# Audio tower: bidirectional state-space scan, routed experts, windowed attention, top-k layers

A Trainium2 kernel in raw Bass, and a series of changes to it. Each change is traced through the code, then its result is given.

Each batch passes through three stages, and `run` keeps three batches in flight: stage 1 of batch `b`, stage 2 of `b - 1` and stage 3 of `b - 2`. Every compute engine merges its three stage generators in the fixed order of its digit string, so each engine has one instruction stream. Stage 1 does the convolution and the chunked bidirectional scan in `xs`, stage 2 the routed experts and windowed attention, and stage 3 the top-k layers. SP loads the input, spreads the decays through `rows_d` into the four `ab` buffers and stores the output. Semaphores from `COUNTS`, whose wait values `Signal` computes for each batch, order the per-batch traffic between engines through SBUF and the three PSUM tensors.

## The inputs

The reference program's inputs, by name, type and shape:

~~~text
x: float32 [32, 80000]
L0_attn_fwd_Win: float32 [548, 128]
L0_attn_fwd_convw: float32 [288, 4]
L0_attn_fwd_convb: float32 [288]
L0_attn_fwd_dtbias: float32 [4]
L0_attn_fwd_Alog: float32 [4]
L0_attn_fwd_D: float32 [4]
L0_attn_fwd_normw: float32 [256]
L0_attn_fwd_Wout: float32 [128, 256]
L0_attn_bwd_Win: float32 [548, 128]
L0_attn_bwd_convw: float32 [288, 4]
L0_attn_bwd_convb: float32 [288]
L0_attn_bwd_dtbias: float32 [4]
L0_attn_bwd_Alog: float32 [4]
L0_attn_bwd_D: float32 [4]
L0_attn_bwd_normw: float32 [256]
L0_attn_bwd_Wout: float32 [128, 256]
L0_attn_proj_W: float32 [128, 256]
L0_attn_proj_b: float32 [128]
L0_attn_ln_g: float32 [128]
L0_attn_ln_b: float32 [128]
L0_ffn_gate_w: float32 [128, 8]
L0_ffn_gate_b: float32 [8]
L0_ffn_w1: float32 [8, 128, 512]
L0_ffn_b1: float32 [8, 512]
L0_ffn_w2: float32 [8, 512, 128]
L0_ffn_b2: float32 [8, 128]
L1_attn_Wq: float32 [128, 128]
L1_attn_Wk: float32 [128, 128]
L1_attn_bk: float32 [128]
L1_attn_Wv: float32 [128, 128]
L1_attn_pos: float32 [16, 8]
L1_ffn_input_patterns: float32 [512, 128]
L1_ffn_process_input_weights: float32 [256, 512]
L1_ffn_process_values: float32 [256, 64]
L1_ffn_output_input_weights: float32 [512, 64]
L1_ffn_output_patterns: float32 [512, 128]
~~~

## The kernel

This version passes the check below. Parts that the changes do not touch are left out, as marked.

~~~python
from contextlib import ExitStack
import numpy as np
import concourse.bass as bass
from concourse import mybir
ALU = mybir.AluOpType
ACT = mybir.ActivationFunctionType
F32 = mybir.dt.float32
U32 = mybir.dt.uint32
AX = mybir.AxisListType
P = 128
HOP = 128
L = 626
REAL = 625
TILES = 5
W = TILES * P
NS = 16
NH = 4
HD = 64
CH = 6
Q = 105
S = CH * Q
WIN = NS + Q
SC = Q + 1
SE = SC + NS
RING = 4
PAD = 20
UW = PAD + W + 4
TAPS = 4
BC = 48
CW = 2 * P + BC
E = 8
BATCHES = E * TILES // 4
KB = 4
AW = 8
TAIL = AW - 1
NI, NP_, NO = 512, 256, 512
K1, K2, K3 = 64, 128, 64
EPS = 1e-5
GONE = -3.0e38
HQ = S // 2
HALF_UNITS = 20
DA_UNIT = 8
DA_AT = 352
LAYOUT = [
# ... lines 45 to 52 left out
SETUP = [("wconv", 2 * CW), ("convw", 2 * TAPS * CW), ("wout", 4 * P), ("projT", 2 * P)]
AT, COLS, SETUP_COLS = {}, 0, 0
# ... lines 55 to 60 left out
COUNTS = dict(
    x_in=32, xT_ps=1, xT_sb=1, h_ps=1, h_sb=1, var1=3, rstd1=3, u_done=1, uT_ps=1, u_sb=1,
    dt_ps=1, dt_arg=3, dt_act=3, dA_ps=1, dA_sb=1, dA_out=16, ab0=48, ab1=48, ab2=48, ab3=48, proj_ps=HALF_UNITS, proj_sb=HALF_UNITS,
    scanned=12, mix_ps=12, m_done=12, y_ps=12, y_tmp=12, y_gated=2, pad_zero=1, y_sq=2,
    o_ps=1, ub=1, r_norm=1, attn_scaled=2, h1_done=1,
    var2=3, rstd2=3, u2_done=1, u2T_ps=1, u2T_sb=1, gate_ps=1, gate_arg=1, gate_exp=1,
    gate_done=1, gT_ps=1, gT_sb=1, b2_ps=1, acc_done=BATCHES + 1, hid_ps=2 * E * KB, hid_sb=2 * E * KB, exp_ps=BATCHES,
    u3_done=1, u3T_ps=1, u3T_sb=1, qkv_ps=6, qkv_sb=6, lg_max=1, lg_done=1, lg_exp=1, den_tree=2, den_done=1, weighted=1, val_tree=4, att_done=1,
    attT_ps=1, h3_done=1, u4_done=1, u4T_ps=1, u4T_sb=1,
    h3_kept=1, a1_ps=5, a1_sb=5, sel1=5, s1T_ps=5, s1T_sb=5, a2_ps=5, a2_sb=5, top2=5, e2=5, sel2=5,
    wT_ps=5, wT_sb=5, agg_ps=5, agg_sb=5, a3_ps=5, a3_sb=5, sel3=5, oT_ps=5, oT_sb=5, fin_ps=5, out_sb=5, out_dma=32,
)
PE_ORDER = ("13333322321222222222222323223223222232322222222322222222233232222222222222222223222222222222222323233333"
            "31232322222213111333111111111111111111111111111111111111131111111111111111111111111111111113111111111111"
            "11311331311233233")
ACT_ORDER = ("33331222222232322122222222222222322322232222232223222232222222222222222222222322222222233333332222222222"
             "22222222222222222222222222222222233322222222222222223333333313232222223331311111111211111111111111111111"
             "11111111111111111111311111311131332")
DVE_ORDER = ("23332323323333332333323333323332333233333323333333323333233333233123233333321311133333323132311111111111"
             "1211111113111133333331221333")
POOL_ORDER = ("332112222222221112111")
def merged(order, *stages):
    for digit in order:
        stage = stages[int(digit) - 1]
        if stage is not None:
            next(stage, None)
def last_expert(i):
    return (4 * i + 3) // TILES
class Signal:
    def __init__(self, sem, per):
        self.s, self.per = sem, per
    def __call__(self, b, k):
        return b * self.per + (k + 1)
def audio_tower(nc, NB, consts_d, setup_d, x_d, out_d, rows_d):
    ctx = ExitStack()
    with ctx:
        def sb(name, shape, dt=F32):
            return ctx.enter_context(nc.sbuf_tensor(name, shape, dt))
        def ps(name, n):
            return ctx.enter_context(nc.psum_tensor(name, [P, n], F32))
        G = {n: Signal(ctx.enter_context(nc.semaphore(n)), c) for n, c in COUNTS.items()}
        weights_in = ctx.enter_context(nc.semaphore("weights_in"))
        setup_done = ctx.enter_context(nc.semaphore("setup_done"))
        fused_ps = ctx.enter_context(nc.semaphore("fused_ps"))
        link1, link2, link3 = (ctx.enter_context(nc.semaphore(f"link{i + 1}")) for i in range(3))
        alog_held = ctx.enter_context(nc.semaphore("alog_held"))
        a_exp = ctx.enter_context(nc.semaphore("a_exp"))
        pool_setup = ctx.enter_context(nc.semaphore("pool_setup"))
        cst = sb("cst", [P, COLS])
        hid = sb("hid", [P, 2, KB, W])
        def c(name, rows=P):
            at, n = AT[name]
            return cst[0:rows, at:at + n]
        def staged(name):
            at, n = AT[name]
            return hid[:].rearrange("p a j w -> p (a j w)")[:, at:at + n]
        ident = c("ident")
        wconv = sb("wconv_s", [P, 2, TAPS, CW])
        nega = c("alog")
        fused = sb("fused", [P, 4, P])
        skip = sb("skip", [P, 4, P])
        zero1 = sb("zero1", [P, 1, 1])
        tick = sb("tick", [P, 1])
        tick_pool = sb("tick_pool", [P, 1])
        mhalf = sb("mhalf", [P, 10])
        x_sb = sb("x_sb", [P, TILES, P])
        h = sb("h", [P, TILES, P])
        stats = [sb(f"stats{i}", [P, TILES, 6]) for i in range(2)]
        mv = [sb(f"mv{i}", [P, TILES, 2]) for i in range(2)]
        nmean = [sb(f"nmean{i}", [P, TILES]) for i in range(2)]
        vare = [sb(f"vare{i}", [P, 10]) for i in range(2)]
        rstd = [sb(f"rstd{i}", [P, 10]) for i in range(2)]
        u = sb("u", [P, TILES, P])
        xT = u[:].rearrange("p t d -> p (t d)")
        ub = sb("ub_t", [P, TILES, P])
        u_fm = sb("u_fm", [P, 2, UW])
        dtw = sb("dtw", [WIN, 5, 2 * CH * NH])
        dts = sb("dts", [WIN, 2 * CH, NH])
        dtA_wide = sb("dtA", [WIN, P])
        dtA = dtA_wide[:, 0:2 * CH * NH]
        dAT = sb("dAT", [2 * CH * NH, SE])
        ab = [sb(f"ab{i}", [WIN, NH, SE]) for i in range(RING)]
        xs_all = sb("xs", [P, 2, 2, CH + 1, WIN])
        xs4 = xs_all[:].rearrange("p d g c t -> p d g (c t)")
        states = xs_all[:].rearrange("p d g c t -> p (d g) c t")[:, :, :, 0:NS]
        zs4 = sb("zs", [P, 2, 2, W])[:]
        xs, zs, ysq = [xs4[:, d] for d in range(2)], [zs4[:, d, :, 0:S] for d in range(2)], [zs4[:, d] for d in range(2)]
        Bw = [sb(f"Bw{d}", [NS, CH, WIN]) for d in range(2)]
        Cs = [sb(f"Cs{d}", [NS, CH, WIN]) for d in range(2)]
        Mt = [sb(f"Mt{d}", [WIN, NH, WIN]) for d in range(2)]
        Xw = [sb(f"Xw{d}", [WIN, NH, HD]) for d in range(2)]
        yg = sb("yg", [P, 4, W])
        h2 = sb("h2", [P, TILES, P])
        un = sb("un", [P, TILES, P])
        uT = sb("uT", [P, W])
        lgt = sb("lgt", [P, 6, TILES, E])
        top8 = sb("top8", [P, TILES, E])
# ... lines 158 to 171 left out
        best = sb("best", [P, TILES, 8])
        nmax = sb("nmax", [P, TILES])
        rsum = sb("rsum", [P, TILES])
        work = sb("work", [P, 2, NI])
        m8 = sb("m8", [P, 3, 8])
        selT = sb("selT", [P, 4 * P])
        aggT = sb("aggT", [HD, P])
        pS, pM, pD = ps("pS", 3 * 512), ps("pM", 3 * 512), ps("pD", 2 * 512)
        B0, B1, B2 = 0, 512, 1024
        def tok(t):
            return slice(t * P, (t + 1) * P)
        def tap(d, i, lo, n):
            at = PAD + lo + i - (TAPS - 1)
            return u_fm[:, d, at:at + n]
        def step_window(d, ch):
            at = PAD + ch * Q - NS
            return u_fm[:, d, at:at + WIN]
        def weights_of(d, unit):
            if unit < 3:
                lo, n = ((2 * P, BC), (0, P), (P, P))[unit]
                return [(wconv[:, d, i, lo:lo + n], i) for i in range(TAPS)]
            z = c("wz").rearrange("p (d g n) -> p d g n", d=2, g=2)
            return [(z[:, d, unit - 3, :], TAPS - 1)]
        block = ctx.enter_context(nc.Block())
        @block.sync
        def _(sp):
# ... lines 198 to 200 left out
            for lo, hi in zip(cuts, cuts[1:]):
                sp.dma_start(cst[:, lo:hi], consts_d[:, lo:hi]).then_inc(weights_in, 16)
            sp.dma_start(hid[:].rearrange("p a j w -> p (a j w)")[:, 0:SETUP_COLS], setup_d[:, :]).then_inc(weights_in, 16)
            sp.wait_ge(pool_setup, 1)
            def load(b):
                sp.wait_ge(G["xT_ps"].s, G["xT_ps"](b, 0))
                xb = x_d[bass.ds(b, 1), :, :]
                sp.dma_start(x_sb[:, 0:4, :], xb[:, 0:4 * P, :].rearrange("o (t p) d -> p (o t) d", p=P)).then_inc(G["x_in"].s, 16)
                sp.dma_start(x_sb[0:REAL - 4 * P, 4, :], xb[:, 4 * P:REAL, :].rearrange("o p d -> p (o d)")).then_inc(G["x_in"].s, 16)
            def store(b):
                sp.wait_ge(G["out_sb"].s, G["out_sb"](b, TILES))
                o = out_d[bass.ds(b, 1), :, :]
                sp.dma_start(o[:, 0:4 * P, :].rearrange("o (t p) d -> p (o t) d", p=P), hk[:, 0:4, :]).then_inc(G["out_dma"].s, 16)
                sp.dma_start(o[:, 4 * P:L, :].rearrange("o p d -> p (o d)"), hk[0:L - 4 * P, 4, :]).then_inc(G["out_dma"].s, 16)
            def spread_decays(b):
                sp.wait_ge(G["dA_sb"].s, G["dA_sb"](b, 1))
                sp.wait_ge(G["scanned"].s, G["scanned"](b, 0))
                sp.dma_start(rows_d.rearrange("k (h t) -> (k h) t", h=NH), dAT[:]).then_inc(G["dA_out"].s, 16)
                sp.wait_ge(G["dA_out"].s, G["dA_out"](b, 16))
                for k in range(2 * CH):
                    ch, d = divmod(k, 2)
                    at = d * CH + ch
                    sp.wait_ge(G["m_done"].s, G["m_done"](b, max(k + 1 - RING, 0)))
                    sp.dma_start(ab[k % RING][:].rearrange("p h t -> p (h t)"),
                                 rows_d[at:at + 1, :].broadcast_to((WIN, NH * SE))).then_inc(G[f"ab{k % RING}"].s, 16)
            for b in range(3):
                load(b)
                spread_decays(b)
            with sp.Fori(3, NB) as b:
                load(b)
                store(b - 3)
                spread_decays(b)
            for b in range(NB - 3, NB):
                store(b)
            sp.wait_ge(G["out_dma"].s, NB * 32 + 1)
        def first(b):
            return isinstance(b, int) and b == 0
        def run(engine, order, stage1, stage2, stage3):
            merged(order, stage1(engine, 0), None, None)
            merged(order, stage1(engine, 1), stage2(engine, 0), None)
            with engine.Fori(2, NB) as b:
                merged(order, stage1(engine, b), stage2(engine, b - 1), stage3(engine, b - 2))
            merged(order, None, stage2(engine, NB - 1), stage3(engine, NB - 2))
            merged(order, None, None, stage3(engine, NB - 1))
        def normalized(pool, i, k, b, dst, src):
            var, rs = G[f"var{i + 1}"], G[f"rstd{i + 1}"]
            pool.wait_ge(var.s, var(b, k))
            nc.gpsimd.tensor_tensor(rstd[i][:, 0:TILES], vare[i][:, 0:TILES], mhalf[:, 0:TILES], ALU.pow).then_inc(rs.s, 1)
            pool.wait_ge(rs.s, rs(b, k))
            nc.gpsimd.tensor_tensor(tick_pool[:], zero1[:, 0, :], zero1[:, 0, :], ALU.add)
            for t in range(TILES):
                last = nc.gpsimd.tensor_scalar(dst[:, t, :], src[:, t, :], nmean[i][:, t:t + 1], rstd[i][:, t:t + 1], ALU.add, ALU.mult)
            return last
        def pool_stage1(pool, b):
# ... lines 255 to 257 left out
            pool.wait_ge(G["r_norm"].s, G["r_norm"](b, 0))
            nc.gpsimd.tensor_tensor(ub[:], u[:], c("projb").unsqueeze(1).broadcast_to((P, TILES, P)), ALU.add).then_inc(G["ub"].s, 1)
            yield
            for d in range(2):
# ... lines 262 to 265 left out
                pool.wait_ge(G["y_tmp"].s, G["y_tmp"](b, 11 + d))
                pool.wait_ge(G["proj_sb"].s, G["proj_sb"](b, HALF_UNITS))
                for g in range(2):
                    for c0, c1, n in ((0, CH - 1, Q), (CH - 1, CH, L - (CH - 1) * Q)):
                        dst = yg[:, 2 * d + g, :] if d == 0 else yg[:, 2 * d + g, L - 1::-1]
                        last = nc.gpsimd.tensor_tensor(dst[:, c0 * Q:c0 * Q + (c1 - c0) * n].rearrange("p (c t) -> p c t", t=n),
                                                       xs_all[:, d, g, c0:c1, NS:NS + n],
                                                       zs[d][:, g, c0 * Q:c0 * Q + (c1 - c0) * n].rearrange("p (c t) -> p c t", t=n), ALU.mult)
                last.then_inc(G["y_gated"].s, 1)
            nc.gpsimd.memset(states, 0.0).then_inc(G["pad_zero"].s, 1)
            yield
            pool.wait_ge(G["var1"].s, G["var1"](b, 2))
            nc.gpsimd.tensor_tensor(rstd[0][:], vare[0][:], mhalf[:], ALU.pow).then_inc(G["rstd1"].s, 1)
            yield
            normalized(pool, 0, 3, b, u, ub).then_inc(G["r_norm"].s, 1)
            pool.wait_ge(G["r_norm"].s, G["r_norm"](b, 1))
            nc.gpsimd.tensor_tensor(u[:], u[:], c("lng").unsqueeze(1).broadcast_to((P, TILES, P)), ALU.mult).then_inc(G["attn_scaled"].s, 1)
            yield
            pool.wait_ge(G["attn_scaled"].s, G["attn_scaled"](b, 1))
            nc.gpsimd.tensor_tensor(u[:], u[:], c("lnb").unsqueeze(1).broadcast_to((P, TILES, P)), ALU.add).then_inc(G["attn_scaled"].s, 1)
            yield
            pool.wait_ge(G["attn_scaled"].s, G["attn_scaled"](b, 2))
            nc.gpsimd.tensor_tensor(h[:], h[:], u[:], ALU.add).then_inc(G["h1_done"].s, 1)
        def pool_stage2(pool, b):
            pool.wait_ge(G["u4T_ps"].s, G["u4T_ps"](b, 0))
            normalized(pool, 1, 1, b, un, h).then_inc(G["u2_done"].s, 1)
            yield
            normalized(pool, 1, 2, b, un, h2).then_inc(G["u3_done"].s, 1)
            yield
            pool.wait_ge(G["lg_max"].s, G["lg_max"](b, 1))
            nc.gpsimd.tensor_tensor(lg, lg, red[:, 0:1, :].broadcast_to((P, AW, W)), ALU.subtract).then_inc(G["lg_done"].s, 1)
            yield
            pool.wait_ge(G["lg_exp"].s, G["lg_exp"](b, 1))
            nc.gpsimd.tensor_tensor(red, lg[:, 0:4, :], lg[:, 4:8, :], ALU.add).then_inc(G["den_tree"].s, 1)
            yield
            pool.wait_ge(G["den_tree"].s, G["den_tree"](b, 1))
            nc.gpsimd.tensor_tensor(red[:, 0:2, :], red[:, 0:2, :], red[:, 2:4, :], ALU.add).then_inc(G["den_tree"].s, 1)
            yield
            pool.wait_ge(G["den_tree"].s, G["den_tree"](b, 2))
            nc.gpsimd.tensor_tensor(red[:, 0, :], red[:, 0, :], red[:, 1, :], ALU.add).then_inc(G["den_done"].s, 1)
            yield
            pool.wait_ge(G["den_done"].s, G["den_done"](b, 1))
            for w in range(AW // 2, AW):
                last = nc.gpsimd.tensor_tensor(lg[:, w, :], lg[:, w, :], v[:, w:w + W], ALU.mult)
            last.then_inc(G["val_tree"].s, 1)
            for j, n in enumerate((4, 2, 1)):
                yield
                if j == 0:
                    pool.wait_ge(G["weighted"].s, G["weighted"](b, 1))
                pool.wait_ge(G["val_tree"].s, G["val_tree"](b, j + 1))
                nc.gpsimd.tensor_tensor(lg[:, 0:n, :], lg[:, 0:n, :], lg[:, n:2 * n, :], ALU.add).then_inc(G["val_tree"].s, 1)
            yield
            normalized(pool, 1, 3, b, un, h2).then_inc(G["u4_done"].s, 1)
        def pool_stage3(pool, b):
            pool.wait_ge(G["h3_done"].s, G["h3_done"](b, 1))
            pool.wait_ge(G["out_dma"].s, G["out_dma"](b, 0))
            nc.gpsimd.tensor_tensor(hk[:], h2[:], zero1[:].broadcast_to((P, TILES, P)), ALU.add).then_inc(G["h3_kept"].s, 1)
            yield
        @block.gpsimd
        def _(pool):
            nc.gpsimd.memset(x_sb[:, 4, :], 0.0)
            nc.gpsimd.memset(u_fm[:], 0.0)
            nc.gpsimd.memset(zero1[:], 0.0)
            nc.gpsimd.memset(mhalf[:], -0.5)
            nc.gpsimd.memset(dtA_wide[:], 0.0)
            nc.gpsimd.memset(dAT[:, 0:1], 0.0)
            nc.gpsimd.memset(dAT[:, SC:SE], 1.0)
            nc.gpsimd.memset(states, 0.0)
            nc.gpsimd.memset(yg[:, :, L:W], 0.0)
            nc.gpsimd.memset(q[:, W:], 0.0)
            nc.gpsimd.memset(v[:, W:], 0.0).then_inc(pool_setup, 1)
            run(pool, POOL_ORDER, pool_stage1, pool_stage2, pool_stage3)
        def pe_stage1(pe, b):
            pe.wait_ge(G["x_in"].s, G["x_in"](b, 32))
            pe.wait_ge(G["r_norm"].s, G["r_norm"](b, 0))
            for t in range(TILES):
                last = nc.tensor.transpose(pS[:, tok(t)], x_sb[:, t, :], ident)
            last.then_inc(G["xT_ps"].s, 1)
            yield
            pe.wait_ge(G["xT_sb"].s, G["xT_sb"](b, 1))
            for t in range(TILES):
# ... lines 347 to 361 left out
            for n in range(HALF_UNITS):
# ... lines 363 to 369 left out
                if n == DA_UNIT:
                    pe.wait_ge(G["dt_act"].s, G["dt_act"](b, 3))
                    at = 512 * (n % 3) + DA_AT
                    nc.tensor.transpose(pS[:, at:at + WIN], dtA_wide[:], ident[0:WIN, 0:WIN]).then_inc(G["dA_ps"].s, 1)
                blocks = weights_of(d, unit)
                rows = BC if unit == 0 else P
                for j, (wt, i) in enumerate(blocks):
                    last = nc.tensor.matmul(pS[0:rows, 512 * (n % 3):512 * (n % 3) + HQ], wt, tap(d, i, half * HQ, HQ),
                                            start=(j == 0), stop=(j == len(blocks) - 1))
                last.then_inc(G["proj_ps"].s, 1)
            def mix(k):
                ch, d = divmod(k, 2)
                at = B1 * (k % 2)
                yield
                if k >= 2:
                    pe.wait_ge(G["m_done"].s, G["m_done"](b, k - 1))
                nc.tensor.matmul(pS[0:WIN, at:at + WIN], Bw[d][:, ch, :], Cs[d][:, ch, :], start=True, stop=True)
                yield
                if k >= 2:
                    pe.wait_ge(G["y_tmp"].s, G["y_tmp"](b, k - 1))
                elif k == 0:
                    pe.wait_ge(G["pad_zero"].s, G["pad_zero"](b, 0))
                for g in range(2):
                    last = nc.tensor.transpose(pS[0:WIN, at + P + g * P:at + P + (g + 1) * P], xs[d][:, g, ch * WIN:(ch + 1) * WIN], ident)
                last.then_inc(G["mix_ps"].s, 1)
            def combine(k):
                ch, d = divmod(k, 2)
                yield
                if k:
                    pe.wait_ge(G["y_tmp"].s, G["y_tmp"](b, k))
                for g in range(2):
                    nc.tensor.matmul(pS[:, B2 + g * WIN:B2 + (g + 1) * WIN], skip[:, 2 * d + g, :], xs[d][:, g, NS + ch * WIN:NS + (ch + 1) * WIN],
                                     start=(g == 0), stop=False)
                yield
                pe.wait_ge(G["m_done"].s, G["m_done"](b, k + 1))
                for hh in range(NH):
                    g, r = divmod(hh, 2)
                    last = nc.tensor.matmul(pS[r * HD:(r + 1) * HD, B2 + g * WIN:B2 + (g + 1) * WIN], Xw[d][:, hh, :], Mt[d][:, hh, :],
                                            start=False, stop=(g == 1))
                last.then_inc(G["y_ps"].s, 1)
# ... lines 410 to 434 left out
        def pe_stage2(pe, b):
# ... lines 436 to 458 left out
            def up(n):
                e, j = divmod(n // 2, KB)
                yield
                if n == 0:
                    pe.wait_ge(G["acc_done"].s, G["acc_done"](b, 1))
                if n >= 2:
                    pe.wait_ge(G["hid_sb"].s, G["hid_sb"](b, n - 1))
                lo = W // 2 * (n % 2)
                nc.tensor.matmul(pM[:, 512 * (n % 2):512 * (n % 2) + W // 2], w1[:, e, j * P:(j + 1) * P], uT[:, lo:lo + W // 2],
                                 start=True, stop=True).then_inc(G["hid_ps"].s, 1)
            def down(i):
                yield
                pe.wait_ge(G["acc_done"].s, G["acc_done"](b, i + 1))
                pe.wait_ge(G["hid_sb"].s, G["hid_sb"](b, 8 * (last_expert(i) + 1)))
                for m in range(4 * i, 4 * i + 4):
                    e, t = divmod(m, TILES)
                    for j in range(KB):
                        last = nc.tensor.matmul(pM[:, B2 + P * (m % 4):B2 + P * (m % 4 + 1)], hid[:, e % 2, j, tok(t)], w2[:, e, j, :],
                                                start=(j == 0), stop=(j == KB - 1))
                last.then_inc(G["exp_ps"].s, 1)
# ... lines 479 to 493 left out
            for n in range(6):
# ... lines 495 to 498 left out
                nc.tensor.matmul(pM[:, 512 * (n % 3):512 * (n % 3) + W // 2], c(("wq", "wk", "wv")[n // 2]), uT[:, lo:lo + W // 2],
                                 start=True, stop=True).then_inc(G["qkv_ps"].s, 1)
            yield
            pe.wait_ge(G["att_done"].s, G["att_done"](b, 1))
# ... lines 503 to 510 left out
        def pe_stage3(pe, b):
            pe.wait_ge(G["u4T_sb"].s, G["u4T_sb"](b, 1))
            pe.wait_ge(G["out_sb"].s, G["out_sb"](b, 0))
            for t in range(TILES):
# ... lines 515 to 517 left out
                at = 512 * (t % 2)
                nc.tensor.matmul(pD[:, at:at + NI], u4T[:, tok(t)], c("ipT"), start=True, stop=True).then_inc(G["a1_ps"].s, 1)
            for t in range(TILES):
                yield
# ... lines 522 to 535 left out
            for t in range(TILES):
# ... lines 537 to 552 left out
                pe.wait_ge(G["agg_sb"].s, G["agg_sb"](b, t + 1))
                nc.tensor.matmul(pD[:, 0:NO], aggT[:], c("owT", HD), start=True, stop=True).then_inc(G["a3_ps"].s, 1)
            for t in range(TILES):
                yield
# ... lines 557 to 571 left out
        def _(pe):
            pe.wait_ge(weights_in, 80)
            pe.wait_ge(pool_setup, 1)
            wo = staged("wout").rearrange("p (k i) -> p k i", k=4)
            pj = staged("projT").rearrange("p (d m) -> p d m", d=2)
            for k in range(4):
                last = nc.tensor.matmul(pS[:, k * P:(k + 1) * P], wo[:, k, :], pj[:, k // 2, :], start=True, stop=True)
            last.then_inc(fused_ps, 1)
            pe.wait_ge(setup_done, 1)
            run(pe, PE_ORDER, pe_stage1, pe_stage2, pe_stage3)
        def act_stage1(act, b):
            act.wait_ge(G["xT_ps"].s, G["xT_ps"](b, 1))
            act.wait_ge(G["h1_done"].s, G["h1_done"](b, 0))
            nc.scalar.copy(xT, pS[:, 0:W]).then_inc(G["xT_sb"].s, 1)
            yield
            act.wait_ge(G["h_ps"].s, G["h_ps"](b, 1))
            if not first(b):
                act.wait_ge(G["acc_done"].s, G["acc_done"](b - 1, 1))
            nc.scalar.copy(h[:].rearrange("p t d -> p (t d)"), pS[:, 0:W]).then_inc(G["h_sb"].s, 1)
            yield
            act.wait_ge(G["uT_ps"].s, G["uT_ps"](b, 1))
            nc.scalar.copy(u_fm[:, 0, PAD:PAD + W], pS[:, 0:W])
            nc.scalar.copy(u_fm[:, 1, PAD + L - 1:PAD + L - 1 - W:-1], pS[:, 0:W]).then_inc(G["u_sb"].s, 1)
            yield
            act.preload_act_table_set("natural_log_exp_and_others")
            act.wait_ge(G["dt_arg"].s, G["dt_arg"](b, 1))
            nc.scalar.activation(dtw[:, 1, :], dtw[:, 1, :], ACT.Exp, scale=-1.0).then_inc(G["dt_act"].s, 1)
            yield
            act.wait_ge(G["dt_arg"].s, G["dt_arg"](b, 2))
            nc.scalar.activation(dtw[:, 3, :], dtw[:, 2, :], ACT.Ln).then_inc(G["dt_act"].s, 1)
            yield
            act.wait_ge(G["dt_arg"].s, G["dt_arg"](b, 3))
            nc.scalar.activation(dtA[:], dtA[:], ACT.Exp, scale=2.0 ** 20).then_inc(G["dt_act"].s, 1)
            cb = c("convb").rearrange("p (d k) -> p d k", d=2)
            for n in range(HALF_UNITS):
                yield
                d, unit, half = n // 10, n % 10 // 2, n % 2
                px = pS[:, 512 * (n % 3):512 * (n % 3) + HQ]
                lo = half * HQ
                yield
                act.wait_ge(G["proj_ps"].s, G["proj_ps"](b, n + 1))
                if n == DA_UNIT:
                    at = 512 * (n % 3) + DA_AT
                    nc.scalar.copy(dAT[:, 1:SC], pS[0:2 * CH * NH, at + NS:at + WIN]).then_inc(G["dA_sb"].s, 1)
                if unit == 0:
                    nc.scalar.activation(Bw[d][:, half * CH // 2:(half + 1) * CH // 2, NS:WIN], px[0:NS].rearrange("p (c t) -> p c t", c=CH // 2),
                                         ACT.Silu, bias=cb[0:NS, d, 2:3])
                    last = nc.scalar.activation(Cs[d][:, half * CH // 2:(half + 1) * CH // 2, 0:Q], px[32:32 + NS].rearrange("p (c t) -> p c t", c=CH // 2),
                                                ACT.Silu, bias=cb[32:32 + NS, d, 2:3])
                elif unit < 3:
                    last = nc.scalar.activation(xs_all[:, d, unit - 1, half * CH // 2:(half + 1) * CH // 2, NS:WIN], px.rearrange("p (c t) -> p c t", c=CH // 2),
                                                ACT.Silu, bias=cb[:, d, unit - 1:unit])
                else:
                    last = nc.scalar.activation(zs[d][:, unit - 3, lo:lo + HQ], px, ACT.Silu)
                last.then_inc(G["proj_sb"].s, 1)
            for k in range(2 * CH):
                yield
                ch, d = divmod(k, 2)
                act.wait_ge(G["y_ps"].s, G["y_ps"](b, k + 1))
                nc.scalar.copy(xs[d][:, :, NS + ch * WIN:NS + (ch + 1) * WIN], pS[:, B2:B2 + 2 * WIN].rearrange("p (g t) -> p g t", g=2)).then_inc(G["y_tmp"].s, 1)
            yield
            for d in range(2):
                yield
                act.wait_ge(G["y_gated"].s, G["y_gated"](b, d + 1))
                nc.scalar.square(ysq[d], yg[:, 2 * d:2 * d + 2]).then_inc(G["y_sq"].s, 1)
        def act_stage2(act, b):
            act.wait_ge(G["u2T_ps"].s, G["u2T_ps"](b, 1))
            nc.scalar.copy(uT[:], pM[:, 0:W]).then_inc(G["u2T_sb"].s, 1)
            yield
            act.preload_act_table_set("natural_log_exp_and_others")
# ... lines 642 to 644 left out
            act.wait_ge(G["gT_ps"].s, G["gT_ps"](b, 1))
            nc.scalar.copy(gT, pM[0:E, 0:W]).then_inc(G["gT_sb"].s, 1)
            for n in range(2 * E * KB):
                yield
# ... lines 649 to 657 left out
            act.wait_ge(G["u3T_ps"].s, G["u3T_ps"](b, 1))
            nc.scalar.copy(uT[:], pM[:, 0:W]).then_inc(G["u3T_sb"].s, 1)
            for n in range(6):
                lo = W // 2 * (n % 2)
# ... lines 662 to 666 left out
                else:
                    nc.scalar.copy((q, None, v)[n // 2][:, lo:lo + W // 2], px).then_inc(G["qkv_sb"].s, 1)
            yield
            act.wait_ge(G["lg_done"].s, G["lg_done"](b, 1))
            nc.scalar.activation(lg, lg, ACT.Exp).then_inc(G["lg_exp"].s, 1)
            yield
            act.wait_ge(G["u4T_ps"].s, G["u4T_ps"](b, 1))
            nc.scalar.copy(u4T[:], pM[:, 0:W]).then_inc(G["u4T_sb"].s, 1)
        def act_stage3(act, b):
            for t in range(TILES):
                yield
                act.wait_ge(G["a1_ps"].s, G["a1_ps"](b, t + 1))
                at = 512 * (t % 2)
                nc.scalar.activation(a1[:, t, :], pD[:, at:at + NI], ACT.Gelu).then_inc(G["a1_sb"].s, 1)
            for t in range(TILES):
                yield
# ... lines 683 to 685 left out
                act.wait_ge(G["a2_ps"].s, G["a2_ps"](b, t + 1))
                nc.scalar.activation(a2[:, t, :], pD[:, 512:512 + NP_], ACT.Gelu).then_inc(G["a2_sb"].s, 1)
            yield
            for t in range(TILES):
# ... lines 690 to 692 left out
            for t in range(TILES):
# ... lines 694 to 700 left out
                act.wait_ge(G["a3_ps"].s, G["a3_ps"](b, t + 1))
                nc.scalar.activation(a1[:, t, :], pD[:, 0:NO], ACT.Gelu, scale=rsum[:, t:t + 1]).then_inc(G["a3_sb"].s, 1)
            for t in range(TILES):
                yield
# ... lines 705 to 707 left out
        def _(act):
            act.wait_ge(weights_in, 80)
            act.wait_ge(pool_setup, 1)
            act.wait_ge(alog_held, 1)
            nc.scalar.activation(nega[:], nega[:], ACT.Exp).then_inc(a_exp, 1)
            for d in range(2):
                for ch in range(CH):
                    nc.scalar.copy(Bw[d][:, ch, 0:NS], ident[0:NS, 0:NS])
                    last = nc.scalar.copy(Cs[d][:, ch, Q:WIN], ident[0:NS, 0:NS])
            last.then_inc(a_exp, 1)
            run(act, ACT_ORDER, act_stage1, act_stage2, act_stage3)
        def linker(dve, sem):
            n = [0]
            def link(ins, lag=0):
                n[0] += 1
                ins.then_inc(sem, 1)
                if n[0] > lag:
                    dve.wait_ge(sem, n[0] - lag)
            return link
        def moments(link, i, src, var):
            for t in range(TILES):
                last = nc.vector.bn_stats(stats[i][:, t, :], src[:, t, :])
            link(last)
            for t in range(TILES):
                last = nc.vector.bn_aggr(mv[i][:, t, :], stats[i][:, t, :])
            link(last)
            nc.vector.tensor_scalar(nmean[i][:], mv[i][:, :, 0], -1.0, None, ALU.mult)
            nc.vector.tensor_scalar(vare[i][:, 0:TILES], mv[i][:, :, 1], EPS, None, ALU.add).then_inc(var.s, 1)
        def dve_stage1(dve, b):
# ... lines 737 to 741 left out
            ND = 2 * CH * NH
# ... lines 743 to 760 left out
            def scan(k):
                yield
                arrived = G[f"ab{k % RING}"]
                dve.wait_ge(arrived.s, arrived(b, 16 * (k // RING + 1)))
                decays = ab[k % RING][:].rearrange("p h t -> p (h t)")
                nc.vector.tensor_tensor_scan(decays, decays, c("scan_src", WIN), 0.0, ALU.mult, ALU.add).then_inc(G["scanned"].s, 1)
            def weigh(k):
                ch, d = divmod(k, 2)
                at = B1 * (k % 2)
                yield
                dve.wait_ge(G["mix_ps"].s, G["mix_ps"](b, k + 1))
                nc.vector.tensor_tensor(Xw[d][:], pS[0:WIN, at + P:at + 3 * P].rearrange("p (h e) -> p h e", h=NH),
                                        dts[:, d * CH + ch, :].unsqueeze(2).broadcast_to((WIN, NH, HD)), ALU.mult)
                dve.wait_ge(G["scanned"].s, G["scanned"](b, k + 1))
                nc.vector.tensor_tensor(Mt[d][:], ab[k % RING][:, :, 1:SE],
                                        pS[0:WIN, at:at + WIN].unsqueeze(1).broadcast_to((WIN, NH, WIN)), ALU.mult).then_inc(G["m_done"].s, 1)
# ... lines 777 to 794 left out
        def dve_stage2(dve, b):
# ... lines 796 to 818 left out
            for j in range(2):
                link(nc.vector.tensor_tensor(lgt[:, 4 + j], c("iota8").unsqueeze(1).broadcast_to(wide),
                                             lgt[:, 3, :, j:j + 1].broadcast_to(wide), ALU.is_equal))
                link(nc.vector.tensor_tensor(lgt[:, 4 + j], lgt[:, 4 + j], top8[:, :, j:j + 1].broadcast_to(wide), ALU.mult))
            nc.vector.tensor_tensor(gate[:], lgt[:, 4], lgt[:, 5], ALU.add).then_inc(G["gate_done"].s, 1)
            yield
            dve.wait_ge(G["b2_ps"].s, G["b2_ps"](b, 1))
            dve.wait_ge(G["h3_kept"].s, G["h3_kept"](b, 0))
            nc.vector.tensor_tensor(h2[:].rearrange("p t d -> p (t d)"), h[:].rearrange("p t d -> p (t d)"), pM[:, 0:W],
                                    ALU.add).then_inc(G["acc_done"].s, 1)
            for i in range(BATCHES):
                yield
# ... lines 831 to 848 left out
            link(nc.vector.tensor_tensor(red[:, 0:2, :], red[:, 0:2, :], red[:, 2:4, :], ALU.max))
            nc.vector.tensor_tensor(red[:, 0, :], red[:, 0, :], red[:, 1, :], ALU.max).then_inc(G["lg_max"].s, 1)
            yield
            dve.wait_ge(G["den_tree"].s, G["den_tree"](b, 1))
            for w in range(AW // 2):
                last = nc.vector.tensor_tensor(lg[:, w, :], lg[:, w, :], v[:, w:w + W], ALU.mult)
# ... lines 855 to 858 left out
            yield
            dve.wait_ge(G["val_tree"].s, G["val_tree"](b, 4))
            nc.vector.tensor_tensor(att[:], lg[:, 0, :], red[:, 1, :], ALU.mult).then_inc(G["att_done"].s, 1)
            yield
            dve.wait_ge(G["attT_ps"].s, G["attT_ps"](b, 1))
            nc.vector.tensor_tensor(h2[:].rearrange("p t d -> p (t d)"), h2[:].rearrange("p t d -> p (t d)"), pM[:, 0:W],
                                    ALU.add).then_inc(G["h3_done"].s, 1)
            yield
            dve.wait_ge(G["h3_done"].s, G["h3_done"](b, 1))
            moments(link, 1, h2, G["var2"])
            dve.sem_clear(link2)
        def dve_stage3(dve, b):
            link = linker(dve, link3)
            def places(spare):
                return [work[:, 0, :], work[:, 1, :], a2[:, spare:spare + 2, :].rearrange("p t n -> p (t n)")]
            def take_top(tiles, src, k, work, firsts=None):
                nc.vector.memset(tick[:], 0.0)
                for r in range(k // 8):
# ... lines 877 to 884 left out
                    if r == 0 and firsts is not None:
                        lo, hi = tiles[0], tiles[-1] + 1
                        nc.vector.tensor_scalar(nmax[:, lo:hi], firsts[:, lo:hi, 0], -1.0, None, ALU.mult).then_inc(G["top2"].s, len(tiles))
            def select(tiles, work, done):
                for i, t in enumerate(tiles):
                    nc.vector.scalar_tensor_tensor(a1[:, t, :], work[i], GONE, a1[:, t, :], ALU.is_equal, ALU.mult).then_inc(done.s, 1)
                    if i == 0:
                        link(nc.vector.memset(tick[:], 0.0))
                yield
                dve.wait_ge(done.s, done(b, tiles[-1] + 1))
            def out(t):
                yield
                dve.wait_ge(G["fin_ps"].s, G["fin_ps"](b, t + 1))
                nc.vector.tensor_tensor(hk[:, t, :], hk[:, t, :], pD[:, 512:512 + P], ALU.add).then_inc(G["out_sb"].s, 1)
            groups = [range(0, 3), range(3, TILES)]
            for tiles in groups:
# ... lines 901 to 932 left out
        def _(dve):
            dve.wait_ge(weights_in, 80)
            nc.vector.tensor_scalar(nega[:], c("alog"), 88.5, None, ALU.min).then_inc(alog_held, 1)
            wb = staged("wconv").rearrange("p (d n) -> p d n", d=2).unsqueeze(2).broadcast_to((P, 2, TAPS, CW))
            for d in range(2):
                nc.vector.tensor_tensor(wconv[:, d], wb[:, d], staged("convw").rearrange("p (d i n) -> p d i n", d=2, i=TAPS)[:, d], ALU.mult)
            dve.wait_ge(a_exp, 2)
            nc.vector.tensor_scalar(nega[:], nega[:], -1.0, None, ALU.mult)
            for k in range(4):
                nc.vector.tensor_scalar(skip[:, k, :], ident, c("dskip")[:, k:k + 1], None, ALU.mult)
            dve.wait_ge(fused_ps, 1)
            for k in range(4):
                last = nc.vector.tensor_scalar(fused[:, k, :], pS[:, k * P:(k + 1) * P], c("normw")[:, k:k + 1], None, ALU.mult)
            last.then_inc(setup_done, 1)
            dve.wait_ge(setup_done, 1)
            run(dve, DVE_ORDER, dve_stage1, dve_stage2, dve_stage3)
def constants():
    k = np.arange(HOP)[:, None].astype(np.float64)
    t = np.arange(HOP)[None, :].astype(np.float64)
    D = np.cos(np.pi * (2.0 * t + 1.0) * k / (2.0 * HOP))
    scale = np.full((HOP, 1), np.sqrt(2.0 / HOP))
    scale[0, 0] = np.sqrt(1.0 / HOP)
    dct = (scale * D).astype(np.float32).T
    src = np.zeros((WIN, NH, SE), np.float32)
    src[:NS, :, 0] = 1.0
    for j in range(NS, WIN):
        src[j, :, j - NS + 1] = 1.0
    live = np.zeros((WIN, 2), np.float32)
    live[NS:, 0], live[:NS, 1] = 1.0, 1.0
    tail = np.zeros((P, AW, TAIL), np.float32)
    for w in range(AW):
        tail[:, w, TAIL - w:] = GONE
    return dict(ident=np.eye(P, dtype=np.float32), dct=dct, scan_src=src, live=live, mean256=np.full((P, 1), 1 / 256, np.float32),
                iota8=np.tile(np.arange(E, dtype=np.float32), (P, 1)), tail=tail)
def laid_out(a):
# ... lines 968 to 973 left out
    o["dtb"] = rows(np.concatenate([np.tile(a[f"L0_attn_{d}_dtbias"], CH) for d in dirs]))
    o["alog"] = rows(np.concatenate([np.tile(a[f"L0_attn_{d}_Alog"], CH) for d in dirs]))
    o["wdt"] = np.concatenate([x[544:548].T for x in w], 1)
    o["wz"] = np.concatenate([x[0:256].T for x in w], 1)
    def bc(x):
        gap = np.zeros(x.shape[:-1] + (NS,), x.dtype)
        return np.concatenate([x[..., 0:272], gap, x[..., 272:288]], -1)
# ... lines 981 to 998 left out
    o["pos"] = np.tile(a["L1_attn_pos"], (8, 1))
# ... lines 1000 to 1007 left out
def packed(parts, layout, cols):
    out = np.zeros((P, cols), np.float32)
    for name, n in layout:
        at = AT[name][0]
        v = parts[name]
        v = v.reshape(v.shape[0], -1)
        out[0:v.shape[0], at:at + n] = v
    return out
def kernel(**inputs):
# ... lines 1017 to 1019 left out
    NB = a["x"].shape[0]
    nc = bacc.Bacc("TRN2", target_bir_lowering=False, num_devices=1, dynamic_dma_scratch_size=8192)
    parts = {**constants(), **laid_out(a)}
    consts, setup = packed(parts, LAYOUT, COLS), packed(parts, SETUP, SETUP_COLS)
    x = np.ascontiguousarray(a["x"]).reshape(NB, REAL, HOP)
    cd = nc.dram_tensor("in_weights", consts.shape, F32, kind="ExternalInput").ap()
    sd = nc.dram_tensor("in_setup", setup.shape, F32, kind="ExternalInput").ap()
    xd = nc.dram_tensor("in_x", x.shape, F32, kind="ExternalInput").ap()
    od = nc.dram_tensor("out", (NB, L, P), F32, kind="ExternalOutput").ap()
    rd = nc.dram_tensor("decay_rows", (2 * CH, NH * SE), F32, kind="Internal").ap()
    audio_tower(nc, NB, cd, sd, xd, od, rd)
    r = run_bass_kernel_spmd(nc, [{"in_weights": consts, "in_setup": setup, "in_x": x}], core_ids=[0])
    return r.results[0]["out"]
~~~

## The check

Each version is built for the chip and then run in the instruction-level simulator with its race detector on. The run must end, and the outputs must be finite and agree with the reference within bounds. A version can fail by a data race (a PSUM bank conflict among them), a semaphore race, a deadlock, NaN or inf, wrong values, a read of memory that it has not written, or a refusal by the build. The simulator fills memory that was never written with NaN and refuses most reads of bytes that still belong to an earlier tile.

## Change 1, to the kernel above

~~~diff
--- before.py
+++ after.py
@@ -293,13 +293,19 @@
             normalized(pool, 1, 2, b, un, h2).then_inc(G["u3_done"].s, 1)
             yield
             pool.wait_ge(G["lg_max"].s, G["lg_max"](b, 1))
-            nc.gpsimd.tensor_tensor(lg, lg, red[:, 0:1, :].broadcast_to((P, AW, W)), ALU.subtract).then_inc(G["lg_done"].s, 1)
+            for w in range(AW):
+                last = nc.gpsimd.tensor_tensor(lg[:, w, :], lg[:, w, :], red[:, 0, :], ALU.subtract)
+            last.then_inc(G["lg_done"].s, 1)
             yield
             pool.wait_ge(G["lg_exp"].s, G["lg_exp"](b, 1))
-            nc.gpsimd.tensor_tensor(red, lg[:, 0:4, :], lg[:, 4:8, :], ALU.add).then_inc(G["den_tree"].s, 1)
+            for w in range(4):
+                last = nc.gpsimd.tensor_tensor(red[:, w, :], lg[:, w, :], lg[:, w + 4, :], ALU.add)
+            last.then_inc(G["den_tree"].s, 1)
             yield
             pool.wait_ge(G["den_tree"].s, G["den_tree"](b, 1))
-            nc.gpsimd.tensor_tensor(red[:, 0:2, :], red[:, 0:2, :], red[:, 2:4, :], ALU.add).then_inc(G["den_tree"].s, 1)
+            for w in range(2):
+                last = nc.gpsimd.tensor_tensor(red[:, w, :], red[:, w, :], red[:, w + 2, :], ALU.add)
+            last.then_inc(G["den_tree"].s, 1)
             yield
             pool.wait_ge(G["den_tree"].s, G["den_tree"](b, 2))
             nc.gpsimd.tensor_tensor(red[:, 0, :], red[:, 0, :], red[:, 1, :], ALU.add).then_inc(G["den_done"].s, 1)
@@ -313,7 +319,9 @@
                 if j == 0:
                     pool.wait_ge(G["weighted"].s, G["weighted"](b, 1))
                 pool.wait_ge(G["val_tree"].s, G["val_tree"](b, j + 1))
-                nc.gpsimd.tensor_tensor(lg[:, 0:n, :], lg[:, 0:n, :], lg[:, n:2 * n, :], ALU.add).then_inc(G["val_tree"].s, 1)
+                for w in range(n):
+                    last = nc.gpsimd.tensor_tensor(lg[:, w, :], lg[:, w, :], lg[:, w + n, :], ALU.add)
+                last.then_inc(G["val_tree"].s, 1)
             yield
             normalized(pool, 1, 3, b, un, h2).then_inc(G["u4_done"].s, 1)
         def pool_stage3(pool, b):
~~~

The change replaces four wide Pool `tensor_tensor` calls on `lg` and `red` with loops of per-row calls, where only the last call of each loop increments `lg_done`, `den_tree` or `val_tree`. Two things are to be checked: whether the increment on `last` covers every earlier row a waiter depends on, and whether each in-place row of `lg` or `red` is written only after all its reads.

The subtract loop writes `lg[:, 0, :]` to `lg[:, 7, :]` in eight calls, and the eighth increments `lg_done`, for which ACT waits before `nc.scalar.activation(lg, lg, ACT.Exp)`. The Trainium skill's "GPSIMD Engine Reference" states that a Pool core finishes its share of one instruction before starting the next, and that an instruction completes when all eight cores are done. The last call's completion therefore covers the calls before it. Each loop adds one increment: `lg_done` gets 1, `den_tree` 1 + 1 = 2, `val_tree` 1 + 3 = 4, as `COUNTS` lists.

All eight subtractions read `red[:, 0, :]`, and that loop writes no row of `red`. The first sum writes `red` rows 0 to 3 only after `lg_exp`, which follows `lg_done`, and it reads only `lg`. The second writes rows 0 and 1 and takes rows 2 and 3 as second operand. The value loop writes rows 0 to n - 1 and adds rows n to 2n - 1, for n of 4, 2 and 1. No call reads a row written earlier in its own loop, and a wait separates every level.

Verdict: it passes the check.

Result: the version passed the check.

## Change 2, to the kernel above

~~~diff
--- before.py
+++ after.py
@@ -178,6 +178,9 @@
         aggT = sb("aggT", [HD, P])
         pS, pM, pD = ps("pS", 3 * 512), ps("pM", 3 * 512), ps("pD", 2 * 512)
         B0, B1, B2 = 0, 512, 1024
+        marks = [a1[:, t, 0:NP_] for t in range(TILES)]
+        unlike = [a1[:, t, NP_:2 * NP_] for t in range(TILES)]
+        groups = [range(0, 3), range(3, TILES)]
         def tok(t):
             return slice(t * P, (t + 1) * P)
         def tap(d, i, lo, n):
@@ -272,7 +275,8 @@
                                                        xs_all[:, d, g, c0:c1, NS:NS + n],
                                                        zs[d][:, g, c0 * Q:c0 * Q + (c1 - c0) * n].rearrange("p (c t) -> p c t", t=n), ALU.mult)
                 last.then_inc(G["y_gated"].s, 1)
-            nc.gpsimd.memset(states, 0.0).then_inc(G["pad_zero"].s, 1)
+            nc.gpsimd.memset(xs_all.rearrange("p d g c t -> p (d g) c t")[:, :, :, 0:NS], 0.0)
+            nc.gpsimd.memset(xs4[:, :, :, CH * WIN:], 0.0).then_inc(G["pad_zero"].s, 1)
             yield
             pool.wait_ge(G["var1"].s, G["var1"](b, 2))
             nc.gpsimd.tensor_tensor(rstd[0][:], vare[0][:], mhalf[:], ALU.pow).then_inc(G["rstd1"].s, 1)
~~~

The change adds the names `marks`, `unlike` and `groups`, and replaces the per-batch `states` memset with two memsets, over views of `xs_all` and `xs4`. Two things are to be checked: whether `xs_all`, as `sb` returns it here, accepts `.rearrange` without indexing, and whether the two memsets ending in `pad_zero` clear every state column and no column still in use.

`xs_all` is the tensor made by `sb("xs", [P, 2, 2, CH + 1, WIN])`, and the new expression repeats the one behind `states` without `[:]`. It names the same view: 4 pairs of `d` and `g`, 7 chunks, 16 columns each. `marks`, `unlike` and `groups` are views and ranges that issue no instruction.

In `xs4` each such pair has (CH + 1) * WIN = 847 columns, and chunk 6 starts at CH * WIN = 726. The first memset's last run therefore writes columns 726 to 741. `xs4[:, :, :, CH * WIN:]` covers 726 to 846, so the second memset writes those 16 columns again, on all 128 partitions. The first memset carries no increment, and no `pool.wait_ge` stands between the two calls.

Two Pool writes to the same bytes of `xs` are thus ordered by no semaphore, which is a data race under the check. By the Trainium skill's "GPSIMD Engine Reference" each core serves its own partitions and finishes its share of one instruction before the next. Both calls store 0.0, so a chip would not be harmed.

Verdict: it fails with a data race.

Result: the version failed with a data race.

~~~text
RaceCondition: Single-core race (core 0)
WRITE(xs) without proper synchronization with prior op WRITE(xs) which is Pool instruction #33, but this WRITE is only synchronized with Pool instructions through #23.
Prior Instruction I-382 :  PL Memset out=[dt.float32@xs_set:[[3388, 128], [121, 28], [1, 16]]] mode=Const constant=0 
Current Instruction I-383 :  PL Memset out=[dt.float32@xs_set+726:[[3388, 128], [847, 4], [1, 121]]] mode=Const constant=0  update:S[pad_zero]++1
~~~

## Change 3, on top of change 1

~~~diff
--- before.py
+++ after.py
@@ -319,9 +319,7 @@
                 if j == 0:
                     pool.wait_ge(G["weighted"].s, G["weighted"](b, 1))
                 pool.wait_ge(G["val_tree"].s, G["val_tree"](b, j + 1))
-                for w in range(n):
-                    last = nc.gpsimd.tensor_tensor(lg[:, w, :], lg[:, w, :], lg[:, w + n, :], ALU.add)
-                last.then_inc(G["val_tree"].s, 1)
+                nc.gpsimd.tensor_tensor(lg[:, 0:n, :], lg[:, 0:n, :], lg[:, n:2 * n, :], ALU.add).then_inc(G["val_tree"].s, 1)
             yield
             normalized(pool, 1, 3, b, un, h2).then_inc(G["u4_done"].s, 1)
         def pool_stage3(pool, b):
~~~

The change turns the per-row loop of the final adds over `lg` in `pool_stage2` back into one wide `tensor_tensor` per level. Two things are to be checked: whether `lg[:, 0:n, :]` and `lg[:, n:2 * n, :]` stay disjoint and finished by `weighted` and `val_tree` before each add, and whether `val_tree` still rises by four per batch.

With n equal to 4, 2 and 1, the add takes rows 0 to 3 with 4 to 7, then 0 and 1 with 2 and 3, then 0 with 1. The output is exactly the first operand, element for element, and the second operand shares no row with it. Rows 4 to 7 come from Pool's multiply loop, whose last call gives the batch's first `val_tree` increment. By the Trainium skill's "GPSIMD Engine Reference", cores take Pool instructions in turn and all eight must finish, so that increment covers the four calls. Rows 0 to 3 come from DVE's loop over `range(AW // 2)`, and the wait on `weighted` still stands at `j == 0`.

The waits ask for `G["val_tree"](b, j + 1)`, so the levels need counts 1, 2 and 3 of the batch. The multiply loop gives one increment and each wide add gives one on its own completion: 1 + 3 = 4, equal to `val_tree=4`. DVE's `G["val_tree"](b, 4)` before `att` is met by the third add, when row 0 holds the full sum.

Verdict: it passes the check.

Result: the version passed the check.

## Change 4, on top of change 1

~~~diff
--- before.py
+++ after.py
@@ -140,12 +140,11 @@
         dtA = dtA_wide[:, 0:2 * CH * NH]
         dAT = sb("dAT", [2 * CH * NH, SE])
         ab = [sb(f"ab{i}", [WIN, NH, SE]) for i in range(RING)]
-        xs_all = sb("xs", [P, 2, 2, CH + 1, WIN])
-        xs4 = xs_all[:].rearrange("p d g c t -> p d g (c t)")
-        states = xs_all[:].rearrange("p d g c t -> p (d g) c t")[:, :, :, 0:NS]
+        xs4 = sb("xs", [P, 2, 2, CH * WIN + NS])[:]
+        xs_all = xs4[:, :, :, 0:CH * WIN].rearrange("p d g (c t) -> p d g c t", c=CH)
         zs4 = sb("zs", [P, 2, 2, W])[:]
         xs, zs, ysq = [xs4[:, d] for d in range(2)], [zs4[:, d, :, 0:S] for d in range(2)], [zs4[:, d] for d in range(2)]
-        Bw = [sb(f"Bw{d}", [NS, CH, WIN]) for d in range(2)]
+        Bw = [sb(f"Bw{d}", [NS, CH, P]) for d in range(2)]
         Cs = [sb(f"Cs{d}", [NS, CH, WIN]) for d in range(2)]
         Mt = [sb(f"Mt{d}", [WIN, NH, WIN]) for d in range(2)]
         Xw = [sb(f"Xw{d}", [WIN, NH, HD]) for d in range(2)]
@@ -272,7 +271,8 @@
                                                        xs_all[:, d, g, c0:c1, NS:NS + n],
                                                        zs[d][:, g, c0 * Q:c0 * Q + (c1 - c0) * n].rearrange("p (c t) -> p c t", t=n), ALU.mult)
                 last.then_inc(G["y_gated"].s, 1)
-            nc.gpsimd.memset(states, 0.0).then_inc(G["pad_zero"].s, 1)
+            nc.gpsimd.memset(xs_all.rearrange("p d g c t -> p (d g) c t")[:, :, :, 0:NS], 0.0)
+            nc.gpsimd.memset(xs4[:, :, :, CH * WIN:], 0.0).then_inc(G["pad_zero"].s, 1)
             yield
             pool.wait_ge(G["var1"].s, G["var1"](b, 2))
             nc.gpsimd.tensor_tensor(rstd[0][:], vare[0][:], mhalf[:], ALU.pow).then_inc(G["rstd1"].s, 1)
@@ -336,9 +336,11 @@
             nc.gpsimd.memset(zero1[:], 0.0)
             nc.gpsimd.memset(mhalf[:], -0.5)
             nc.gpsimd.memset(dtA_wide[:], 0.0)
+            for d in range(2):
+                nc.gpsimd.memset(Bw[d][:, :, WIN:P], 0.0)
             nc.gpsimd.memset(dAT[:, 0:1], 0.0)
             nc.gpsimd.memset(dAT[:, SC:SE], 1.0)
-            nc.gpsimd.memset(states, 0.0)
+            nc.gpsimd.memset(xs4, 0.0)
             nc.gpsimd.memset(yg[:, :, L:W], 0.0)
             nc.gpsimd.memset(q[:, W:], 0.0)
             nc.gpsimd.memset(v[:, W:], 0.0).then_inc(pool_setup, 1)
@@ -391,14 +393,14 @@
                 yield
                 if k >= 2:
                     pe.wait_ge(G["m_done"].s, G["m_done"](b, k - 1))
-                nc.tensor.matmul(pS[0:WIN, at:at + WIN], Bw[d][:, ch, :], Cs[d][:, ch, :], start=True, stop=True)
+                nc.tensor.matmul(pS[:, at:at + WIN], Bw[d][:, ch, :], Cs[d][:, ch, :], start=True, stop=True)
                 yield
                 if k >= 2:
                     pe.wait_ge(G["y_tmp"].s, G["y_tmp"](b, k - 1))
                 elif k == 0:
                     pe.wait_ge(G["pad_zero"].s, G["pad_zero"](b, 0))
                 for g in range(2):
-                    last = nc.tensor.transpose(pS[0:WIN, at + P + g * P:at + P + (g + 1) * P], xs[d][:, g, ch * WIN:(ch + 1) * WIN], ident)
+                    last = nc.tensor.transpose(pS[:, at + P + g * P:at + P + (g + 1) * P], xs[d][:, g, ch * WIN:ch * WIN + P], ident)
                 last.then_inc(G["mix_ps"].s, 1)
             def combine(k):
                 ch, d = divmod(k, 2)
~~~

The change shrinks `xs` to `CH * WIN + NS` columns, pads `Bw` to `P` columns, and widens the `mix` matmul and transposes to 128 output partitions. Two things are to be checked: whether the seven further `xs` columns each transpose reads are initialized and free of concurrent writers, and whether the new views and memsets of `xs4` and `Bw` cover every column read.

A transpose of step k reads columns `ch * WIN` to `ch * WIN + 127`: its own 121 and the first seven state columns of the next chunk. At ch = 5 that ends at 732, inside 742. Batch 0 has them zero from `nc.gpsimd.memset(xs4, 0.0)` under `pool_setup`; later batches wait for `pad_zero` at `k == 0`. The convolution writes only `NS:WIN` of a chunk. The `y_tmp` copy of step k does reach those columns, but it waits for `y_ps`, which follows `combine(k)`, whose `m_done` wait needs DVE, which waits for this transpose's `mix_ps`. Pool's memsets wait for all 12 `y_tmp`.

`xs_all` now views columns 0 to 725 as six chunks. One memset clears 6 x 16 state columns, the other columns 726 to 741; they are disjoint, and `pad_zero` sits on the second.

`Bw` has columns 0 to 15 from `ident`, 16 to 120 from Silu and 121 to 127 from the setup memset, so all 128 are written. The outputs have 128 partitions to match, and DVE's `weigh` reads only `pS[0:WIN, ...]` of them.

Verdict: it passes the check.

Result: the version passed the check.
